# Padding of the second half's expert slot regions moved from the end of routing to an early fill of the whole slot buffer on the GpSimd queue

A Trainium2 kernel in raw Bass, reviewed for correctness before it was run.

## The reference

~~~python
import numpy as np
import jax
import jax.numpy as jnp
def _softmax(x, axis=-1):
    return jax.nn.softmax(x, axis=axis)
def _gelu(x):
    return jax.nn.gelu(x, approximate=True)
def _silu(x):
    return jax.nn.silu(x)
def _sigmoid(x):
    return jax.nn.sigmoid(x)
def _layernorm(x, axis=-1, eps=1e-05):
    m = jnp.mean(x, axis=axis, keepdims=True)
    v = jnp.var(x, axis=axis, keepdims=True)
    return (x - m) / jnp.sqrt(v + eps)
def _scatter_add(tgt, idx, src, axis=0):
    return tgt.at[idx].add(src)
def _segment_sum(src, seg, n):
    return jax.ops.segment_sum(src, seg, n)
kernel_name = 'mk_adj_ffn_d1_adj_r2_523c96'
def setup_inputs(seed: int=0):
    np.random.seed(seed)
    _w = jnp.asarray
    def _rec_inputs():
        import jax
        import jax.numpy as jnp
        _gk = jax.random.key(seed)
        x = 7.22e-05 + 1 * jax.random.normal(jax.random.fold_in(_gk, 1), (4096, 512), jnp.float32)
        _a = jax.random.bernoulli(jax.random.fold_in(_gk, 2), 0.00195312, (4096, 4096))
        _a = jnp.logical_or(_a, jnp.swapaxes(_a, -1, -2))
        _a = jnp.logical_or(_a, jnp.eye(4096, dtype=bool))
        _af = _a.astype(jnp.float32)
        adj = _af
        return (x, adj)
    x, adj = _rec_inputs()
    def _L0_gnn_setup():
        import jax, jax.numpy as jnp
        import numpy as np
        N = 4096
        D = 512
        key = jax.random.key(seed)
        ks = jax.random.split(key, 13)
        w_scale = 1.0 / np.sqrt(D)
        inp = {'query': jax.random.normal(ks[0], (N, D), dtype=jnp.float32), 'key': jax.random.normal(ks[1], (N, D), dtype=jnp.float32), 'value': jax.random.normal(ks[2], (N, D), dtype=jnp.float32), 'adj_matrix': jax.random.randint(ks[3], (N, N), 0, 2).astype(jnp.float32), 'Wq': jax.random.normal(ks[4], (D, D), dtype=jnp.float32) * w_scale, 'bq': jax.random.normal(ks[5], (D,), dtype=jnp.float32) * 0.01, 'Wk': jax.random.normal(ks[6], (D, D), dtype=jnp.float32) * w_scale, 'bk': jax.random.normal(ks[7], (D,), dtype=jnp.float32) * 0.01, 'Wv': jax.random.normal(ks[8], (D, D), dtype=jnp.float32) * w_scale, 'bv': jax.random.normal(ks[9], (D,), dtype=jnp.float32) * 0.01, 'Wm': jax.random.normal(ks[10], (D, D), dtype=jnp.float32) * w_scale, 'bm': jax.random.normal(ks[11], (D,), dtype=jnp.float32) * 0.01}
        return inp
    _L0_gnn_all = _L0_gnn_setup()
    _L0_gnn_in = {k: v for k, v in _L0_gnn_all.items() if k in ('key', 'value', 'Wq', 'bq', 'Wk', 'bk', 'Wv', 'bv', 'Wm', 'bm')}
    del _L0_gnn_all
    def _L0_ffn_setup():
        import jax, jax.numpy as jnp
        import numpy as np
        IN_DIM = 512
        OUT_DIM = 512
        NUM_EXPERTS = 8
        TOP_K = 2
        key = jax.random.key(seed)
        ks = jax.random.split(key, 5)
        s = 1.0 / np.sqrt(IN_DIM)
        x = jax.random.normal(ks[0], (4, 1024, IN_DIM), dtype=jnp.float32)
        Wg = jax.random.uniform(ks[1], (IN_DIM, NUM_EXPERTS), jnp.float32, -s, s)
        bg = jnp.zeros((NUM_EXPERTS,), jnp.float32)
        We = jax.random.uniform(ks[2], (NUM_EXPERTS, OUT_DIM, IN_DIM), jnp.float32, -s, s)
        be = jax.random.uniform(ks[3], (NUM_EXPERTS, OUT_DIM), jnp.float32, -s, s)
        return {'x': x, 'Wg': Wg, 'bg': bg, 'We': We, 'be': be}
    _L0_ffn_all = _L0_ffn_setup()
    _L0_ffn_in = {k: v for k, v in _L0_ffn_all.items() if k in ('Wg', 'bg', 'We', 'be')}
    del _L0_ffn_all
    return {'x': x, 'adj': adj, 'L0_gnn_key': _L0_gnn_in['key'], 'L0_gnn_value': _L0_gnn_in['value'], 'L0_gnn_Wq': _L0_gnn_in['Wq'], 'L0_gnn_bq': _L0_gnn_in['bq'], 'L0_gnn_Wk': _L0_gnn_in['Wk'], 'L0_gnn_bk': _L0_gnn_in['bk'], 'L0_gnn_Wv': _L0_gnn_in['Wv'], 'L0_gnn_bv': _L0_gnn_in['bv'], 'L0_gnn_Wm': _L0_gnn_in['Wm'], 'L0_gnn_bm': _L0_gnn_in['bm'], 'L0_ffn_Wg': _L0_ffn_in['Wg'], 'L0_ffn_bg': _L0_ffn_in['bg'], 'L0_ffn_We': _L0_ffn_in['We'], 'L0_ffn_be': _L0_ffn_in['be']}
def reference(x, adj, L0_gnn_key, L0_gnn_value, L0_gnn_Wq, L0_gnn_bq, L0_gnn_Wk, L0_gnn_bk, L0_gnn_Wv, L0_gnn_bv, L0_gnn_Wm, L0_gnn_bm, L0_ffn_Wg, L0_ffn_bg, L0_ffn_We, L0_ffn_be):
    import jax
    import jax.numpy as jnp
    def _L0_gnn_ref(query, key, value, adj_matrix, Wq, bq, Wk, bk, Wv, bv, Wm, bm):
        import jax, jax.numpy as jnp
        import numpy as np
        N = 4096
        D = 512
        q = query @ Wq.T + bq
        k = key @ Wk.T + bk
        v = value @ Wv.T + bv
        scale = q.shape[0] ** 0.5
        scores = jnp.einsum('nd,md->nm', q, k) / scale
        adj_scores = scores * adj_matrix
        adj_scores = jnp.where(jnp.abs(adj_scores) < 1e-05, -1000000000.0, adj_scores)
        prob = jax.nn.softmax(adj_scores, axis=-1)
        x = jnp.einsum('nm,md->nd', prob, v)
        return x @ Wm.T + bm
    def _L0_ffn_ref(x, Wg, bg, We, be):
        import jax, jax.numpy as jnp
        import numpy as np
        IN_DIM = 512
        OUT_DIM = 512
        NUM_EXPERTS = 8
        TOP_K = 2
        gate = jax.nn.softmax(x @ Wg + bg, axis=-1)
        topk_vals, topk_idx = jax.lax.top_k(gate, TOP_K)
        onehot = jax.nn.one_hot(topk_idx, NUM_EXPERTS, dtype=gate.dtype)
        gate_sparse = jnp.einsum('bsk,bske->bse', topk_vals, onehot)
        gate_sparse = gate_sparse / jnp.sum(gate_sparse, axis=-1, keepdims=True)
        y = jnp.einsum('bsi,eoi->bseo', x, We) + be[None, None, :, :].transpose(0, 1, 2, 3)
        out = jnp.einsum('bseo,bse->bso', y, gate_sparse)
        return out
    x = x + _L0_gnn_ref(_layernorm(x, axis=-1), L0_gnn_key, L0_gnn_value, adj, L0_gnn_Wq, L0_gnn_bq, L0_gnn_Wk, L0_gnn_bk, L0_gnn_Wv, L0_gnn_bv, L0_gnn_Wm, L0_gnn_bm)
    x = x + _L0_ffn_ref(_layernorm(x, axis=-1)[None], L0_ffn_Wg, L0_ffn_bg, L0_ffn_We, L0_ffn_be)[0]
    return x
_drawn_inputs = setup_inputs
def setup_inputs(seed=0):
    import zlib
    import numpy as np
    out = dict(_drawn_inputs(seed))
    spreads = {'L0_ffn_bg': (0.0, 0.1)}
    factors = {'L0_gnn_bq': 8.0, 'L0_gnn_bk': 8.0, 'L0_ffn_be': 3.43}
    for name, (base, spread) in spreads.items():
        noise = np.random.default_rng([zlib.crc32(name.encode()), seed]).standard_normal(out[name].shape)
        drawn = base * np.exp(spread * noise) if base else spread * noise
        out[name] = jnp.asarray(drawn.astype(out[name].dtype))
    for name, factor in factors.items():
        out[name] = (out[name] * factor).astype(out[name].dtype)
    return out
~~~

## The kernel before

This version passed the check below.

Parts that the change does not touch are left out, as marked.

~~~python
from contextlib import ExitStack
import concourse.bass as bass
from concourse import mybir
F32 = mybir.dt.float32
F16 = mybir.dt.float16
U32 = mybir.dt.uint32
ALU = mybir.AluOpType
ACT = mybir.ActivationFunctionType
AX_X = mybir.AxisListType.X
P = 128
NEG = -1e9
THRESHOLD = 1e-5
EPS = 1e-5
WS = 16.0
def graph_attention_moe_kernel(nc, x, adj, keyT, valueT, Wq, bq, Wk, bk, Wv, bv, WmT, bm, Wg, bg, WeT, be, outs):
    N, D = x.shape
    E = WeT.shape[0]
    KC = D // P
    T = N // P
    GT = D // P
    G = T // GT
    GW = GT * P
    CW = 512
    C = N // CW
    MT = CW // P
    HALVES = len(outs)
    TH = T // HALVES
    NH = N // HALVES
    REGION = TH + 1
    DUMMY = E * REGION
    BLOCKS = (2 * NH + E * (P - 1)) // P
    SEQ = HALVES * BLOCKS
    TURN = 16
    LEAD = 31
    AHEAD = 2
    TOKS = 16
    ROW = D + 2
    RING = 8
    YB = 4
    BEHIND = 4
    ADJ, PTR, SB, LAG = 4, 4, 4, 2
    GATE_STEPS, PICK_STEPS, SLOT_STEPS = 9, 2, 5
    TURNS_AFTER = ((), (0, 1), (2, 3), ())
    TABLE_STEPS = 16
    assert TURN % RING == 0 and TURN == TOKS and SEQ - 2 * LEAD == TURN and (T % HALVES) == 0
    PIECES = 4
    WP = D // 2
    assert E * 2 == TH and E == C and CW == D
    PRIMED = 16
    SS = WS * float(N) ** 0.5
    assert D == 512 and GW == 512 and SS == 1024.0
    WORK = 17922
    ctx = ExitStack()
    with ctx:
        def sb(name, shape, dt):
            return ctx.enter_context(nc.sbuf_tensor(name, shape, dt))
        def sem(name):
            return ctx.enter_context(nc.semaphore(name))
        key_region = sb("key_region", [P, 2 * KC * N], F16)
        val_region = sb("val_region", [P, 2 * T * D], F16)
        work = sb("work", [P, WORK], F32)
        kT = key_region[:, :].rearrange("p (c h k n) -> p c h k n", c=C, h=2, k=KC)
        v = val_region[:, :].rearrange("p (h t d) -> p h t d", h=2, t=T)
        we = key_region[:, :].rearrange("p (e k c h w) -> p e k h c w", e=E, k=KC, c=2, h=2)
        we_parts = key_region[:, :].rearrange("p (i f) -> p i f", i=2 * E)
        raw = val_region[:, 0:8 * KC * D].bitcast(F32).rearrange("p (w k d) -> p w k d", w=4, k=KC)
        wq_raw, wk_raw, wv_raw, wmT_raw = (raw[:, i] for i in range(4))
        taken = [0]
        def carve(words):
            at = taken[0]
            taken[0] += words
            assert taken[0] <= WORK, taken
            return work[:, at:at + words]
        foldA = carve(KC * D).bitcast(F16).rearrange("p (h k d) -> p h k d", h=2, k=KC)
        foldV = carve(KC * D).bitcast(F16).rearrange("p (h k d) -> p h k d", h=2, k=KC)
        key_in = carve(KC * GW).rearrange("p (k n) -> p k n", k=KC)
        val_in = carve(KC * GW).rearrange("p (k n) -> p k n", k=KC)
        x_in = carve(GT * D).rearrange("p (t d) -> p t d", t=GT)
        vT = carve(KC * GW).bitcast(F16).rearrange("p (h k n) -> p h k n", h=2, k=KC)
        xnT = carve(KC * GW).bitcast(F16).rearrange("p (h k n) -> p h k n", h=2, k=KC)
# ... lines 81 to 107 left out
        is_spare = q1_words[0:1, BLOCKS * E + BLOCKS:BLOCKS * E + 2 * BLOCKS]
        assert BLOCKS * (E + 2) <= KC * P
        taken[0] = 0
        be_all = carve(E * D).rearrange("p (e d) -> p e d", e=E)
        tokT = carve(YB * KC * P).bitcast(F16).rearrange("p (b h k n) -> p b h k n", b=YB, h=2, k=KC)
        y_tmp = carve(2 * D).rearrange("p (b d) -> p b d", b=2)
        assert taken[0] <= 12288
        moe_words = val_region[:, :].bitcast(F32)
        y_out = moe_words[:, 0:RING * D].rearrange("p (b d) -> p b d", b=RING)
        tok_in = [work[:, at:at + ROW] for at in range(12288, 12288 + YB * ROW, ROW)]
        tok_in += [moe_words[:, at:at + ROW] for at in range(RING * D, RING * D + (TOKS - YB) * ROW, ROW)]
        row_last = moe_words[:, RING * D + (TOKS - YB) * ROW:RING * D + (TOKS - YB + 1) * ROW]
        assert len(tok_in) == TOKS and 12288 + YB * ROW <= 14848
        ident = sb("ident", [P, P], F32)
        ones = sb("ones", [P, P], F32)
# ... lines 123 to 144 left out
        row_sum_ws = sb("row_sum_ws", [P, 1], F32)
        inv_sum = sb("inv_sum", [P, 1], F32)
        iota_e = sb("iota_e", [P, E], F32)
        logits_hi = sb("logits_hi", [P, E], F32)
        logits = sb("logits", [P, E], F32)
        top8 = sb("top8", [P, 8], F32)
        top_idx = sb("top_idx", [P, 8], U32)
        top_idx_f = sb("top_idx_f", [P, 8], F32)
        gap = sb("gap", [P, 1], F32)
        egap = sb("egap", [P, 1], F32)
        den = sb("den", [P, 1], F32)
        gate = sb("gate", [P, 2], F32)
        pick = sb("pick", [P, 2, E], F32)
        picked = sb("picked", [P, E], F16)
        tri = sb("tri", [P, P], F32)
        tri_half = sb("tri_half", [P, P], F16)
        ones_half = sb("ones_half", [P, P], F16)
        row_ids = sb("row_ids", [P, TH], F32)
        pad_row = sb("pad_row", [P, ROW], F32)
        region_start = sb("region_start", [P, E], F32)
        next_slot = sb("next_slot", [P, E], F32)
        slot_of = sb("slot_of", [P, E], F32)
        slot_junk = sb("slot_junk", [P, E], F32)
        slots_f = sb("slots_f", [P, 2], F32)
        slots_u = sb("slots_u", [P, 2], U32)
        gate_last = sb("gate_last", [P, 2], F32)
        slots_last = sb("slots_last", [P, 2], U32)
        blocks_u = sb("blocks_u", [1, E], U32)
        blocks_f = [sb(f"blocks_f{i}", [1, E + E // 2], F32) for i in range(2)]
        region_gap = sb("region_gap", [1, E], F32)
        nd = sb("nd", [1, 1], F32)
        iota_k = sb("iota_k", [1, BLOCKS], F32)
        tab_f = sb("tab_f", [1, 2, BLOCKS], F32)
        pad_at = sb("pad_at", [1, HALVES, E], U32)
        run_start = sb("run_start", [1, BLOCKS], F32)
        tab_row = sb("tab_row", [1, HALVES * BLOCKS], U32)
        tab_expert = sb("tab_expert", [1, HALVES * BLOCKS], U32)
        tab_first = sb("tab_first", [1, HALVES * BLOCKS], U32)
        tok_ids = sb("tok_ids", [P, TURN], U32)
        tok_gates = sb("tok_gates", [P, TURN], F32)
        tok_id = lambda b: tok_ids[:, b:b + 1]
        tok_gate = lambda b: tok_gates[:, b:b + 1]
        ps = ctx.enter_context(nc.psum_tensor("ps", [P, 8, 512], F32))
        tr_bank = lambda i: ps[:, i % 4, :]
        mm_bank = lambda i: ps[:, 4 + i % 4, :]
        s_bank = lambda c: ps[:, c % SB, :]
        o_bank = ps[:, 4, :]
        o_last = ps[:, 3, :]
        gate_bank = ps[:, 6, 0:2 * E]
        rank_bank = ps[:, 6, 32:32 + E]
        count_bank = ps[:, 6, 48:48 + E]
        y_bank = lambda b: ps[:, b, :]
        tokT_bank = lambda b: ps[:, 5 + 2 * b, :]
        q_dram = nc.dram_tensor("q_scratch", (T, P, 2 * KC * P), F16, kind="Internal").ap()
        slots = [nc.dram_tensor(f"slots{h}", ((DUMMY + 1) * P, ROW), F32, kind="Internal").ap() for h in range(HALVES)]
        x_tiles = x.rearrange("(t p) d -> t p d", p=P)
        x_groups = x.rearrange("(t p) d -> p t d", p=P)
        keyT_v = keyT.rearrange("(k p) n -> p k n", p=P)
        valueT_v = valueT.rearrange("(k p) n -> p k n", p=P)
        adj_tiles = adj.rearrange("(t p) n -> t p n", p=P)
        out_tiles = [o.rearrange("(t p) d -> t p d", p=P) for o in outs]
        weT_parts = WeT.rearrange("e (a k p) (c o) -> (e a) p k c o", a=2, p=P, c=2)
        we_dram = nc.dram_tensor("we_halves", (2 * E, P, PIECES * 2 * WP), F16, kind="Internal").ap()
        wqk_loaded = [sem(f"wqk_loaded{o}") for o in range(KC)]
        wvm_loaded = sem("wvm_loaded")
        b_loaded = sem("b_loaded")
        consts_ready = sem("consts_ready")
# ... lines 212 to 261 left out
        inv_done = sem("inv_done")
        xc_done = sem("xc_done")
        x1_done = sem("x1_done")
        x1_stored = sem("x1_stored")
        piece_loaded = sem("piece_loaded")
        piece_hi = sem("piece_hi")
        piece_lo = sem("piece_lo")
        piece_stored = sem("piece_stored")
        we_loaded = [sem(f"we_loaded{e}") for e in range(E)]
        we_ready = sem("we_ready")
        pads_ready = sem("pads_ready")
        ystats_done = sem("ystats_done")
        ymom_done = sem("ymom_done")
        yvar_done = sem("yvar_done")
        yrstd_done = sem("yrstd_done")
        yn_done = sem("yn_done")
        row_hi = sem("row_hi")
        row_lo = sem("row_lo")
        ynT_loaded = sem("ynT_loaded")
        wg_hi = sem("wg_hi")
        wg_lo = sem("wg_lo")
        halves_ready = sem("halves_ready")
        gate_mm = sem("gate_mm")
        gate_step = sem("gate_step")
        egap_done = sem("egap_done")
        pick_step = sem("pick_step")
        rank_mm = sem("rank_mm")
        slot_step = sem("slot_step")
        gate_put = sem("gate_put")
        slotted = sem("slotted")
        tables_step = sem("tables_step")
        slots_reset = sem("slots_reset")
        tables_done = sem("tables_done")
        padded = [sem(f"padded{h}") for h in range(HALVES)]
        tok_loaded = [sem(f"tok_loaded{b}") for b in range(TOKS)]
        tok_meta = sem("tok_meta")
        tokT_mm = sem("tokT_mm")
        tokT_hi = sem("tokT_hi")
        tokT_lo = sem("tokT_lo")
        y_mm = sem("y_mm")
        y_biased = sem("y_biased")
        y_scaled = sem("y_scaled")
        y_added = [sem(f"y_added{b}") for b in range(RING)]
        is0 = lambda g: isinstance(g, int) and g == 0
        isl = lambda g, n: isinstance(g, int) and g == n - 1
        class Step:
            def __init__(self, first, turn=0, later=False):
                self.first, self.turn, self.later = first, turn, later
                self.middle = middle = LEAD <= first < SEQ - LEAD
                self.h = (first - LEAD) % 2 if middle else int(first >= LEAD)
                if middle:
                    k = (first - LEAD) // 2 + (0 if self.h else LEAD)
                else:
                    k = first if first < LEAD else first - BLOCKS
                at = k + self.h * BLOCKS
                self.at = at if is0(turn) else at + turn * (TURN // 2)
                self.b2, self.bank, self.b8, self.b16 = first % 2, first % YB, first % RING, first % TOKS
            def count(self, back=0):
                return self.turn * TURN + (self.first - back + 1)
            def uses(self, n, back=0):
                return self.turn * (TURN // n) + ((self.first - back) // n + 1)
            def added(self, back):
                return self.uses(RING, back) * 16 + PRIMED
            def has(self, back):
                return self.later or self.first >= back
            def ahead(self):
                return Step(self.first + AHEAD, self.turn)
# ... lines 329 to 336 left out
        def _(sp):
# ... lines 338 to 348 left out
            def load_group(g):
                sp.dma_start(val_in, valueT_v[:, :, bass.ds(g * GW, GW)]).then_inc(val_loaded, 16)
                sp.dma_start(x_in, x_groups[:, bass.ds(g * GT, GT), :]).then_inc(x_loaded, 16)
                sp.dma_start(key_in, keyT_v[:, :, bass.ds(g * GW, GW)]).then_inc(key_loaded, 16)
            load_group(0)
            with sp.Fori(0, G - 1) as g:
                sp.wait_ge(val_lo, g + 1)
                sp.dma_start(val_in, valueT_v[:, :, bass.ds(g * GW + GW, GW)]).then_inc(val_loaded, 16)
                sp.wait_ge(xnT_mm, g * GT + GT)
                sp.wait_ge(r_done, g * GT + GT)
                sp.dma_start(x_in, x_groups[:, bass.ds(g * GT + GT, GT), :]).then_inc(x_loaded, 16)
                sp.wait_ge(key_lo, g + 1)
                sp.dma_start(key_in, keyT_v[:, :, bass.ds(g * GW + GW, GW)]).then_inc(key_loaded, 16)
                sp.wait_ge(proj_lo, g * 8 + 8)
                sp.dma_start(q_dram[bass.ds(g * GT, GT)].rearrange("t p f -> p t f"),
                             q_out.rearrange("p t h k n -> p t (h k n)")).then_inc(q_stored, 16)
            sp.wait_ge(q_stored, 16 * (G - 1))
# ... lines 366 to 378 left out
            def residual_io(t, h):
                sp.wait_ge(x1_done, t + 1)
                settle()
                sp.dma_start(x_res, x_tiles[t + 1]).then_inc(xres_loaded, 16)
                sp.dma_start(out_tiles[h][t - h * TH], x1_out).then_inc(x1_stored, 16)
            def adjacency(t, c):
                sp.wait_ge(s_read, t * C + c - ADJ + 1)
                settle()
                sp.dma_start(adj_in[:, c % ADJ, :], adj_tiles[t, :, c * CW:(c + 1) * CW]).then_inc(adj_loaded[c % ADJ], 16)
            def turn_probs(t, c):
                sp.wait_ge(p_lo, t * C + c + 1)
                settle()
                if not (is0(t) and c < PTR):
                    sp.wait_ge(pv_mm, t * C + c - PTR + 1)
                settle()
                sp.dma_start_transpose(pT[:, c % PTR, :, :], p_split[:, c, :]).then_inc(pT_loaded[c % PTR], 16)
            def turn_rows(t):
                sp.wait_ge(row_lo, t + 1)
                settle()
                sp.dma_start_transpose(ynT, row_split).then_inc(ynT_loaded, 16)
            def attend_io(t, h=None, last=False):
                turn_probs(t - 1, 0)
                turn_probs(t - 1, 1)
                adjacency(t, 4)
                adjacency(t, 5)
                turn_probs(t - 1, 2)
                adjacency(t, 6)
                turn_probs(t - 1, 3)
                if h is not None:
                    residual_io(t - 2, h)
                adjacency(t, 7)
                for c in range(ADJ, C):
                    turn_probs(t - 1, c)
                    if not last and c < C - 1:
                        adjacency(t + 1, c - ADJ)
                    if c == 4 and h is not None:
                        turn_rows(t - 2)
                if not last:
                    sp.wait_ge(s_mm, t * C + C)
                    settle()
                    sp.dma_start(q_in, q_dram[t + 1]).then_inc(q_loaded, 16)
                    adjacency(t + 1, C - 1 - ADJ)
            def pad_regions(h):
                sp.wait_ge(tables_done, h + 1)
                for e in range(E):
                    at = sp.value_load(pad_at[0:1, h, e:e + 1], min_val=0, max_val=(DUMMY - 1) * P)
                    sp.dma_start(slots[h][bass.ds(at, P), :], pad_row[:, :]).then_inc(padded[h], 16)
            for c in range(ADJ, C):
                adjacency(0, c)
            for c in range(ADJ):
                adjacency(1, c)
            attend_io(1)
            with sp.Fori(2, TH + 2) as t:
                attend_io(t, 0)
            attend_io(TH + 2, 1)
            pad_regions(0)
            with sp.Fori(TH + 3, T - 1) as t:
                attend_io(t, 1)
            attend_io(T - 1, 1, last=True)
            for c in range(5):
                turn_probs(T - 1, c)
                if c == 3:
                    residual_io(T - 2, 1)
            for c in range(5, C):
                turn_probs(T - 1, c)
            turn_rows(T - 2)
            def load_block(st):
                if st.has(TOKS):
                    sp.wait_ge(tokT_mm, st.count(TOKS))
                    sp.wait_ge(tok_meta, st.count(TOKS))
                at = sp.value_load(tab_row[0:1, bass.ds(st.at, 1)], min_val=0, max_val=DUMMY * P)
                sp.dma_start(tok_in[st.b16], slots[st.h][bass.ds(at, P), :]).then_inc(tok_loaded[st.b16], 16)
            def expert_ready(e):
                sp.wait_ge(we_loaded[e], 48)
                sp.sem_inc(we_ready, 1)
            lead = lead_steps()
            sp.wait_ge(padded[0], 16 * E)
            for b in range(RING):
                sp.wait_ge(y_added[b], PRIMED)
            sp.wait_ge(slotted, 32 * TH)
            sp.wait_ge(bias_done, T)
            sp.wait_ge(s_mm, T * C)
            sp.wait_ge(p_lo, T * C)
            sp.wait_ge(tables_done, 1)
            for st in lead[:YB]:
                load_block(st)
            expert_ready(0)
            sp.wait_ge(pv_mm, T * C)
            load_block(lead[4])
            load_block(lead[5])
            sp.wait_ge(x1_done, T)
            sp.dma_start(out_tiles[1][TH - 1], x1_out).then_inc(x1_stored, 16)
            for st in lead[6:9]:
                load_block(st)
            expert_ready(1)
            sp.wait_ge(gate_mm, T - 1)
            turn_rows(T - 1)
            for st in lead[9:13]:
                load_block(st)
            expert_ready(2)
            for st in lead[13:16]:
                load_block(st)
            expert_ready(3)
            for st in lead[16:19]:
                load_block(st)
            expert_ready(4)
            for st in lead[19:21]:
                load_block(st)
            expert_ready(5)
            for st in lead[21:23]:
                load_block(st)
            expert_ready(6)
            load_block(lead[23])
            expert_ready(7)
            for st in lead[24:]:
                load_block(st)
            pad_regions(1)
            sp.wait_ge(slotted, 32 * T)
            sp.wait_ge(padded[1], 16 * E)
            for st in turn_steps(0) + tail_steps():
                load_block(st)
            for b in range(RING):
                sp.wait_ge(y_added[b], 16 * len(range(b, SEQ, RING)) + PRIMED)
        @block.gpsimd
        def _(pool):
            nc.gpsimd.memset(ident[:, :], 0.0).then_inc(ident_step, 1)
            pool.wait_ge(ident_step, 1)
            nc.gpsimd.affine_select(out=ident[:, :], in_=ident[:, :], compare_op=ALU.not_equal, fill=1.0, base=0,
                                    pattern=[[-1, P]], channel_multiplier=1).then_inc(consts_ready, 1)
            for e in range(E):
                last = nc.gpsimd.memset(iota_e[:, e:e + 1], float(e))
            last.then_inc(consts_ready, 1)
            nc.gpsimd.memset(neg_half[:, :], -0.5).then_inc(ident_step, 1)
            pool.wait_ge(ident_step, 2)
            nc.gpsimd.memset(tri[:, :], 1.0).then_inc(ident_step, 1)
            nc.gpsimd.memset(pad_row[:, :], 0.0).then_inc(ident_step, 1)
            pool.wait_ge(ident_step, 4)
            nc.gpsimd.affine_select(out=tri[:, :], in_=tri[:, :], compare_op=ALU.is_gt, fill=0.0, base=0,
                                    pattern=[[1, P]], channel_multiplier=-1).then_inc(pads_ready, 1)
            for dst, step, n, base, per_row in ((pad_row[:, D:D + 1], 0, 1, NH, 1), (row_ids[:, :], P, TH, 0, 1),
                                                (iota_k[:, :], 1, BLOCKS, 0, 0), (region_start[:, :], REGION * P, E, 0, 0)):
                nc.gpsimd.iota(dst, pattern=[[step, n]], base=base, channel_multiplier=per_row,
                               allow_small_or_imprecise_dtypes=True).then_inc(pads_ready, 1)
            pool.wait_ge(pads_ready, 5)
            for h in range(HALVES):
                for q in range(2):
                    part = slice(q * P // 2, (q + 1) * P // 2)
                    nc.gpsimd.dma_start(outs[h][NH + q * P // 2:NH + (q + 1) * P // 2, :], pad_row[part, 0:D]
                                        ).then_inc(y_added[4 * h + 2 * q], 16)
                    nc.gpsimd.dma_start(slots[h][DUMMY * P + q * P // 2:DUMMY * P + (q + 1) * P // 2, :], pad_row[part, :]
                                        ).then_inc(y_added[4 * h + 2 * q + 1], 16)
            with pool.Fori(0, G) as g:
                pool.wait_ge(var_done, g + 1)
                nc.gpsimd.tensor_tensor(rstd[:, :], var_eps[:, :], neg_half[:, :], ALU.pow).then_inc(rstd_done, 1)
            def settle():
                pool.sem_inc(wait_passed_pool, 1)
            def inverse_deviation(t):
                pool.wait_ge(yvar_done, t + 1)
                settle()
                nc.gpsimd.tensor_tensor(rstd[:, 0:1], var_eps[:, 0:1], neg_half[:, 0:1], ALU.pow).then_inc(yrstd_done, 1)
            def scatter_row(t, h, i):
                if i:
                    pool.wait_ge(slotted, t * 32 + 16)
                else:
                    pool.wait_ge(slot_step, t * SLOT_STEPS + SLOT_STEPS)
                settle()
                row = row_last if isl(t, T) else row_buf
                gates, where = (gate_last, slots_last) if isl(t, T) else (gate, slots_u)
                nc.gpsimd.tensor_copy(row[:, D + 1:D + 2], gates[:, i:i + 1]).then_inc(gate_put, 1)
                pool.wait_ge(gate_put, t * 2 + i + 1)
                settle()
                nc.gpsimd.indirect_dma_start(
                    out=slots[h], out_offset=bass.IndirectOffsetOnAxis(ap=where[:, i:i + 1], axis=0),
                    in_=row, in_offset=None).then_inc(slotted, 16)
            def scatter_rows(t, h):
                scatter_row(t, h, 0)
                scatter_row(t, h, 1)
            with pool.Fori(0, TH) as t:
                inverse_deviation(t)
                scatter_rows(t, 0)
            with pool.Fori(TH, T - 2) as t:
                inverse_deviation(t)
                scatter_rows(t, 1)
            inverse_deviation(T - 2)
            inverse_deviation(T - 1)
            def add_block(st):
                pool.wait_ge(y_scaled, st.count())
                settle()
                if st.has(1):
                    first = pool.value_load(tab_first[0:1, bass.ds(st.at, 1)], min_val=0, max_val=16)
                if st.has(BEHIND):
                    pool.wait_ge(y_added[(st.first - BEHIND) % RING], st.added(BEHIND))
                    settle()
                for back in (BEHIND // 2,) if st.middle else range(1, BEHIND):
                    if st.has(back):
                        pool.wait_ge(y_added[(st.first - back) % RING], first + (st.added(back) - 16))
                        settle()
                nc.gpsimd.indirect_dma_start(
                    out=outs[st.h], out_offset=bass.IndirectOffsetOnAxis(ap=tok_id(st.b16), axis=0),
                    in_=y_out[:, st.b8, :], in_offset=None, compute_op=ALU.add).then_inc(y_added[st.b8], 16)
            for b in range(RING):
                pool.wait_ge(y_added[b], PRIMED)
                settle()
            pool.wait_ge(x1_stored, 16 * TH)
            pool.wait_ge(tables_done, 1)
            for st in lead_steps():
                add_block(st)
                if st.first in (5, 6):
                    scatter_row(T - 2, 1, int(st.first == 6))
                if st.first in (11, 12):
                    scatter_row(T - 1, 1, int(st.first == 12))
            pool.wait_ge(x1_stored, 16 * T)
            pool.wait_ge(tables_done, 2)
            for back in range(1, BEHIND):
                pool.wait_ge(y_added[(LEAD - back) % RING], Step(LEAD - back).added(0))
            for st in turn_steps(0):
                add_block(st)
# ... lines 596 to 598 left out
        def _(act):
# ... lines 600 to 731 left out
            attend(2, True, True)
            with act.Fori(3, TH + 2) as t:
                attend(t, True, True, True)
            attend(TH + 2, True, stores=True)
            with act.Fori(TH + 3, T - 1) as t:
                attend(t, True)
            act.wait_ge(piece_stored, 16 * PIECES * 2 * E)
# ... lines 739 to 785 left out
        def _(dve):
# ... lines 787 to 834 left out
            def project(g, last=False):
# ... lines 836 to 856 left out
                dve.wait_ge(r_done, g * GT + GT)
                nc.vector.tensor_copy(r_all[:, bass.ds(g * GT, GT)], r_tmp[:, :]).then_inc(r_kept, 1)
                for j in range(KC):
                    dve.wait_ge(proj_hi, g * 8 + 4 + j + 1)
# ... lines 861 to 881 left out
            def row_consts(t):
                nc.vector.tensor_copy(r_cur[:, :], r_all[:, bass.ds(t, 1)]).then_inc(rcur_done, 1)
                dve.wait_ge(rcur_done, t + 1)
            def times_adj(t, c):
# ... lines 886 to 944 left out
            def route_low(t, h):
                dve.wait_ge(row_hi, t + 1)
                last = isl(t, T)
                nc.vector.tensor_copy(row_last[:, D:D + 1] if last else row_id, row_ids[:, bass.ds(t - h * TH, 1)])
                nc.vector.tensor_tensor(row_lo_part, row_last[:, 0:D] if last else yn, row_hi_part,
                                        ALU.subtract).then_inc(row_lo, 1)
# ... lines 951 to 963 left out
                step(nc.vector.scalar_tensor_tensor(logits[:, :], gate_bank[:, E:2 * E], 1.0 / WS, logits_hi[:, :],
                                                    ALU.mult, ALU.add))
                settle()
                step(nc.vector.max(top8[:, :], logits[:, :]))
                settle()
                step(nc.vector.max_index(top_idx[:, :], top8[:, :], logits[:, :]))
                step(nc.vector.tensor_copy(top_idx_f[:, :], top_idx[:, :]))
                step(nc.vector.tensor_tensor(gap[:, :], top8[:, 1:2], top8[:, 0:1], ALU.subtract))
            def route_gates(t):
                gates = gate_last if isl(t, T) else gate
                step = stepper(gate_step, t, GATE_STEPS, 6)
                dve.wait_ge(egap_done, t + 1)
                step(nc.vector.tensor_scalar(den[:, :], egap[:, :], 1.0, None, ALU.add))
                step(nc.vector.reciprocal(gates[:, 0:1], den[:, :]))
                step(nc.vector.tensor_tensor(gates[:, 1:2], gates[:, 0:1], egap[:, :], ALU.mult))
                step = stepper(pick_step, t, PICK_STEPS)
                nc.vector.tensor_scalar(pick[:, 0, :], iota_e[:, :], top_idx_f[:, 0:1], None, ALU.is_equal)
                step(nc.vector.tensor_scalar(pick[:, 1, :], iota_e[:, :], top_idx_f[:, 1:2], None, ALU.is_equal))
                step(nc.vector.tensor_tensor(picked[:, :], pick[:, 0, :], pick[:, 1, :], ALU.add))
            def route_slots(t):
                step = stepper(slot_step, t, SLOT_STEPS)
                dve.wait_ge(rank_mm, t + 1)
                step(nc.vector.tensor_tensor(slot_of[:, :], rank_bank, next_slot[:, :], ALU.add))
                for i in range(2):
                    step(nc.vector.tensor_tensor_reduce(out=slot_junk[:, :], in0=pick[:, i, :], in1=slot_of[:, :],
                                                        scale=1.0, scalar=0.0, op0=ALU.mult, op1=ALU.add,
                                                        accum_out=slots_f[:, i:i + 1]))
                step(nc.vector.tensor_tensor(next_slot[:, :], count_bank, next_slot[:, :], ALU.add))
                step(nc.vector.tensor_copy((slots_last if isl(t, T) else slots_u)[:, :], slots_f[:, :]))
            Z = E // 2
            row0 = slice(0, 1)
            def count_blocks(h):
                step = stepper(tables_step, h, TABLE_STEPS)
                nc.vector.tensor_copy(pad_at[row0, h, :], next_slot[row0, :])
                step(nc.vector.scalar_tensor_tensor(blocks_u[:, :], next_slot[row0, :], float(P - 1),
                                                    region_start[row0, :], ALU.add, ALU.subtract))
                step(nc.vector.tensor_scalar(blocks_u[:, :], blocks_u[:, :], 7, None, ALU.logical_shift_right))
                step(nc.vector.tensor_scalar(blocks_u[:, :], blocks_u[:, :], 1, None, ALU.max))
                for i in range(2):
                    nc.vector.memset(blocks_f[i][:, 0:Z], 0.0)
                step(nc.vector.tensor_copy(blocks_f[0][:, Z:], blocks_u[:, :]))
                nc.vector.tensor_scalar(region_gap[:, :], blocks_f[0][:, Z:], -1.0, float(REGION), ALU.mult, ALU.add)
            def sum_blocks(h):
                step = stepper(tables_step, h, TABLE_STEPS, 4)
                for i, back in enumerate((1, 2, 4)):
                    src, dst = blocks_f[i % 2], blocks_f[(i + 1) % 2]
                    step(nc.vector.tensor_tensor(dst[:, Z:], src[:, Z:], src[:, Z - back:Z - back + E], ALU.add))
                if h:
                    spare = nd[:, 0:1]
                    step(nc.vector.tensor_scalar(spare, blocks_f[1][:, Z + E - 1:Z + E], -1.0, float(BLOCKS), ALU.mult, ALU.add))
                    nc.vector.tensor_scalar(k_real[:, :], iota_k[:, :], spare, None, ALU.subtract)
                    step(nc.vector.tensor_scalar(blocks_f[0][:, Z:], blocks_f[1][:, Z:], spare, None, ALU.add))
            def spread_blocks(h):
                step = stepper(tables_step, h, TABLE_STEPS, 9 if h else 7)
                ends, k_of = (blocks_f[0], k_real) if h else (blocks_f[1], iota_k)
                per_step = lambda row: row.rearrange("p (a e) -> p a e", a=1).to_broadcast([1, BLOCKS, E])
                step(nc.vector.tensor_tensor(behind[:, :, :],
                                             iota_k[:, :].rearrange("p (b a) -> p b a", a=1).to_broadcast([1, BLOCKS, E]),
                                             per_step(ends[:, Z:]), ALU.is_ge))
                step(nc.vector.reduce_sum(tab_f[:, 1, :], behind[:, :, :], AX_X))
                step(nc.vector.tensor_tensor(behind[:, :, :], behind[:, :, :], per_step(region_gap[:, :]), ALU.mult))
                step(nc.vector.reduce_sum(tab_f[:, 0, :], behind[:, :, :], AX_X))
                step(nc.vector.tensor_tensor(tab_f[:, 0, :], tab_f[:, 0, :], k_of[:, :], ALU.add))
            def mark_blocks(h):
                step = stepper(tables_step, h, TABLE_STEPS, 14 if h else 12)
                if h:
                    step(nc.vector.tensor_scalar(is_spare[:, :], tab_f[:, 0, :], 0.0, None, ALU.is_lt))
                    step(nc.vector.tensor_scalar(tab_f[:, 0, :], tab_f[:, 0, :], 0.0, None, ALU.max))
                else:
                    step(nc.vector.tensor_scalar(is_spare[:, :], tab_f[:, 1, :], float(E), None, ALU.is_ge))
                    step(nc.vector.tensor_scalar(tab_f[:, 0, :], tab_f[:, 0, :], float(DUMMY), None, ALU.min))
                nc.vector.memset(run_start[:, 0:1], 0.0)
                step(nc.vector.tensor_tensor(run_start[:, 1:], tab_f[:, 1, 1:], tab_f[:, 1, 0:BLOCKS - 1], ALU.not_equal))
                if h:
                    step(nc.vector.tensor_tensor(run_start[:, 1:], run_start[:, 1:], is_spare[:, 0:BLOCKS - 1], ALU.max))
                    step(nc.vector.scalar_tensor_tensor(tab_f[:, 0, :], is_spare[:, :], float(DUMMY), tab_f[:, 0, :],
                                                        ALU.mult, ALU.add))
                else:
# ... lines 1042 to 1045 left out
                nc.vector.tensor_scalar(tab_expert[:, of_half], tab_f[:, 1, :], float(E - 1), None, ALU.min
                                        ).then_inc(tables_done, 1)
            def first_slots(h):
                if h:
                    dve.wait_ge(tables_done, h)
                nc.vector.tensor_copy(next_slot[:, :], region_start[:, :]).then_inc(slots_reset, 1)
                dve.wait_ge(slots_reset, h + 1)
            def piece_low(i, q):
# ... lines 1054 to 1118 left out
            first_slots(0)
            with dve.Fori(2, TH + 2) as t:
                attend(t, 0)
            attend(TH + 2, 1, counts=True)
            with dve.Fori(TH + 3, T - 1) as t:
                attend(t, 1)
            attend(T - 1, 1)
# ... lines 1126 to 1149 left out
            def block_bias(st):
                e = dve.value_load(tab_expert[0:1, bass.ds(st.at, 1)], min_val=0, max_val=E - 1)
                dve.wait_ge(y_mm, st.count())
                if st.has(2):
# ... lines 1154 to 1160 left out
            route_stats(T - 1)
            dve.wait_ge(tables_done, 1)
            for st in lead:
                block_lo(st.ahead())
# ... lines 1165 to 1186 left out
                if st.first == 14:
                    mark_blocks(1)
            dve.wait_ge(tables_done, 2)
            for st in turn_steps(0):
                block_lo(st.ahead())
# ... lines 1192 to 1197 left out
        def _(pe):
# ... lines 1199 to 1263 left out
            with pe.Fori(1, G) as g:
                project(g)
            assert C == G and not C % 2
            def scores(t, c):
                q = q_in
# ... lines 1269 to 1357 left out
            def multiply_block(st, waits):
                e = pe.value_load(tab_expert[0:1, bass.ds(st.at, 1)], min_val=0, max_val=E - 1)
                if waits:
                    pe.wait_ge(we_ready, e + 1)
# ... lines 1362 to 1367 left out
            for c in range(C):
                times_values(T - 1, c)
                if c == 6:
                    for st in lead[:AHEAD]:
                        turn_block(st)
            pe.wait_ge(tables_done, 1)
            for st in lead:
                turn_block(st.ahead())
# ... lines 1376 to 1384 left out
                if st.first == 10:
                    ranks(T - 1)
            pe.wait_ge(tables_done, 2)
            for st in turn_steps(0):
                turn_block(st.ahead())
# ... lines 1390 to 1394 left out
def kernel(x, adj, L0_gnn_key, L0_gnn_value, L0_gnn_Wq, L0_gnn_bq, L0_gnn_Wk, L0_gnn_bk, L0_gnn_Wv, L0_gnn_bv,
# ... lines 1396 to 1409 left out
    for name, a in laid_out.items():
        a = np.ascontiguousarray(a)
        arrays[f"in_{name}"] = a
        args.append(nc.dram_tensor(f"in_{name}", a.shape, mybir.dt.from_np(a.dtype), kind="ExternalInput").ap())
    halves, rows = 2, x.shape[0] // 2
    results = [nc.dram_tensor(f"out_{h}", (rows + P, x.shape[1]), mybir.dt.float32, kind="ExternalOutput").ap()
# ... lines 1416 to 1420 left out
~~~

## The change

The second half's slot buffer in DRAM is filled with pad rows ahead of time: seven 128-row blocks per projection group and five per attention tile of the first half, 136 blocks in all. GpSimd waits for the whole fill before it scatters the first real row of that half, so any slot no token claims already holds a zero row with gate 0 and a dummy token id. The eight pad writes between the lead blocks and the middle blocks then disappear from the sync engine's path. `pad_at` and `padded` shrink to serve the first half only.

~~~diff
--- before.py
+++ after.py
@@ -43,8 +43,10 @@
     TURNS_AFTER = ((), (0, 1), (2, 3), ())
     TABLE_STEPS = 16
     assert TURN % RING == 0 and TURN == TOKS and SEQ - 2 * LEAD == TURN and (T % HALVES) == 0
     PIECES = 4
+    FILL_GROUP, FILL_TILE = 7, 5
+    assert G * FILL_GROUP + TH * FILL_TILE == DUMMY
     WP = D // 2
     assert E * 2 == TH and E == C and CW == D
     PRIMED = 16
     SS = WS * float(N) ** 0.5
@@ -174,9 +176,9 @@
         region_gap = sb("region_gap", [1, E], F32)
         nd = sb("nd", [1, 1], F32)
         iota_k = sb("iota_k", [1, BLOCKS], F32)
         tab_f = sb("tab_f", [1, 2, BLOCKS], F32)
-        pad_at = sb("pad_at", [1, HALVES, E], U32)
+        pad_at = sb("pad_at", [1, 1, E], U32)
         run_start = sb("run_start", [1, BLOCKS], F32)
         tab_row = sb("tab_row", [1, HALVES * BLOCKS], U32)
         tab_expert = sb("tab_expert", [1, HALVES * BLOCKS], U32)
         tab_first = sb("tab_first", [1, HALVES * BLOCKS], U32)
@@ -291,9 +293,10 @@
         slotted = sem("slotted")
         tables_step = sem("tables_step")
         slots_reset = sem("slots_reset")
         tables_done = sem("tables_done")
-        padded = [sem(f"padded{h}") for h in range(HALVES)]
+        padded = sem("padded")
+        prefilled = sem("prefilled")
         tok_loaded = [sem(f"tok_loaded{b}") for b in range(TOKS)]
         tok_meta = sem("tok_meta")
         tokT_mm = sem("tokT_mm")
         tokT_hi = sem("tokT_hi")
@@ -417,22 +420,22 @@
                     sp.wait_ge(s_mm, t * C + C)
                     settle()
                     sp.dma_start(q_in, q_dram[t + 1]).then_inc(q_loaded, 16)
                     adjacency(t + 1, C - 1 - ADJ)
-            def pad_regions(h):
-                sp.wait_ge(tables_done, h + 1)
+            def pad_regions():
+                sp.wait_ge(tables_done, 1)
                 for e in range(E):
-                    at = sp.value_load(pad_at[0:1, h, e:e + 1], min_val=0, max_val=(DUMMY - 1) * P)
-                    sp.dma_start(slots[h][bass.ds(at, P), :], pad_row[:, :]).then_inc(padded[h], 16)
+                    at = sp.value_load(pad_at[0:1, 0, e:e + 1], min_val=0, max_val=(DUMMY - 1) * P)
+                    sp.dma_start(slots[0][bass.ds(at, P), :], pad_row[:, :]).then_inc(padded, 16)
             for c in range(ADJ, C):
                 adjacency(0, c)
             for c in range(ADJ):
                 adjacency(1, c)
             attend_io(1)
             with sp.Fori(2, TH + 2) as t:
                 attend_io(t, 0)
             attend_io(TH + 2, 1)
-            pad_regions(0)
+            pad_regions()
             with sp.Fori(TH + 3, T - 1) as t:
                 attend_io(t, 1)
             attend_io(T - 1, 1, last=True)
             for c in range(5):
@@ -451,9 +454,9 @@
             def expert_ready(e):
                 sp.wait_ge(we_loaded[e], 48)
                 sp.sem_inc(we_ready, 1)
             lead = lead_steps()
-            sp.wait_ge(padded[0], 16 * E)
+            sp.wait_ge(padded, 16 * E)
             for b in range(RING):
                 sp.wait_ge(y_added[b], PRIMED)
             sp.wait_ge(slotted, 32 * TH)
             sp.wait_ge(bias_done, T)
@@ -491,11 +494,9 @@
             load_block(lead[23])
             expert_ready(7)
             for st in lead[24:]:
                 load_block(st)
-            pad_regions(1)
             sp.wait_ge(slotted, 32 * T)
-            sp.wait_ge(padded[1], 16 * E)
             for st in turn_steps(0) + tail_steps():
                 load_block(st)
             for b in range(RING):
                 sp.wait_ge(y_added[b], 16 * len(range(b, SEQ, RING)) + PRIMED)
@@ -526,11 +527,16 @@
                     nc.gpsimd.dma_start(outs[h][NH + q * P // 2:NH + (q + 1) * P // 2, :], pad_row[part, 0:D]
                                         ).then_inc(y_added[4 * h + 2 * q], 16)
                     nc.gpsimd.dma_start(slots[h][DUMMY * P + q * P // 2:DUMMY * P + (q + 1) * P // 2, :], pad_row[part, :]
                                         ).then_inc(y_added[4 * h + 2 * q + 1], 16)
+            slot_blocks = slots[1].rearrange("(b p) f -> b p f", p=P)
+            def prefill(first, n):
+                for i in range(n):
+                    nc.gpsimd.dma_start(slot_blocks[first + i], pad_row[:, :]).then_inc(prefilled, 16)
             with pool.Fori(0, G) as g:
                 pool.wait_ge(var_done, g + 1)
                 nc.gpsimd.tensor_tensor(rstd[:, :], var_eps[:, :], neg_half[:, :], ALU.pow).then_inc(rstd_done, 1)
+                prefill(g * FILL_GROUP, FILL_GROUP)
             def settle():
                 pool.sem_inc(wait_passed_pool, 1)
             def inverse_deviation(t):
                 pool.wait_ge(yvar_done, t + 1)
@@ -554,9 +560,11 @@
                 scatter_row(t, h, 0)
                 scatter_row(t, h, 1)
             with pool.Fori(0, TH) as t:
                 inverse_deviation(t)
+                prefill(t * FILL_TILE + G * FILL_GROUP, FILL_TILE)
                 scatter_rows(t, 0)
+            pool.wait_ge(prefilled, 16 * DUMMY)
             with pool.Fori(TH, T - 2) as t:
                 inverse_deviation(t)
                 scatter_rows(t, 1)
             inverse_deviation(T - 2)
@@ -993,9 +1001,10 @@
             Z = E // 2
             row0 = slice(0, 1)
             def count_blocks(h):
                 step = stepper(tables_step, h, TABLE_STEPS)
-                nc.vector.tensor_copy(pad_at[row0, h, :], next_slot[row0, :])
+                if not h:
+                    nc.vector.tensor_copy(pad_at[row0, 0, :], next_slot[row0, :])
                 step(nc.vector.scalar_tensor_tensor(blocks_u[:, :], next_slot[row0, :], float(P - 1),
                                                     region_start[row0, :], ALU.add, ALU.subtract))
                 step(nc.vector.tensor_scalar(blocks_u[:, :], blocks_u[:, :], 7, None, ALU.logical_shift_right))
                 step(nc.vector.tensor_scalar(blocks_u[:, :], blocks_u[:, :], 1, None, ALU.max))
~~~

## The check

The check is the build for the chip, then a run in the instruction-level simulator with its race detector on. The run must end, and the outputs must be finite and agree with the reference within bounds. The ways it can end:

A. it passes
B. a data race: two accesses to the same memory (SBUF, PSUM or DRAM) that nothing orders, a PSUM bank conflict among them
C. a semaphore race: a wait that different increments can meet, or an increment or clear that is not ordered with a wait and can change what the wait sees
D. deadlock or hang: instructions wait on each other for ever, whether the build finds the cycle, the simulator stops, or the run times out
E. NaN or inf turns up in an output or on the way
F. wrong values: finite, but they differ from the reference by more than the check allows
G. a read of memory that was never written or still holds another tile's data, or an access out of bounds
H. the build refuses the kernel: no space, an operand or instruction that the hardware rules do not allow, or a check of the builder such as low-precision accumulation
I. the chip stops the program with an error

## The review, before the run

**Fill coverage.** BLOCKS is 39, SEQ 78, REGION 17 and DUMMY 136. The group loop writes blocks 0..55 (`g * 7 + i`). The tile loop writes 56..135 (`t * 5 + 56 + i`, at most 75+56+4). The view has 137 blocks, so all indices are in bounds. Block 136 is the dummy block from the setup DMAs, and nothing overlaps it.

**Fill source.** `pad_row` is complete before use (`pool.wait_ge(pads_ready, 5)`), and no visible line rewrites it. Columns 0..511 are 0, column 512 holds NH+p, and column 513 (the gate) is 0. Safe.

**Fill against scatter.** 136 DMAs of 16 give 2176. `pool.wait_ge(prefilled, 16 * DUMMY)` asks for exactly the total before `Fori(TH, T - 2)`, so no subset of increments can meet it. The half-1 scatters follow on the same engine, so the write-after-write order on `slots[1]` holds. Scatters in the earlier loop go to `slots[0]`, another tensor.

**Fill against block loads.** SP waits `slotted, 32 * T`. The half-1 increments among them come from scatters issued after the fill wait, so the data in `slots[1]` is ordered.

**Padding semantics.** Real rows overwrite pad rows and the rest stay pads. This equals the old write of 128 rows at `next_slot`.

**Half 0.** `pad_regions()` waits `tables_done, 1`, reads `pad_at[0:1, 0, e]` and reaches 16*8 on `padded`. The copy dropped from `count_blocks(1)` carried no increment, so `tables_step` counts are unchanged. The number of semaphores is unchanged.

**Deadlock.** The new wait depends only on DMAs already issued. No cycle found.

**Least trusted place: SP's read of the second half's table.** The old `pad_regions(1)` did more than write pads. It began with `sp.wait_ge(tables_done, h + 1)`, i.e. `tables_done` ≥ 2. The change removes that wait, and SP goes from the lead loads to `sp.wait_ge(slotted, 32 * T)` and then `load_block` for the middle steps. `load_block` executes `sp.value_load(tab_row[0:1, bass.ds(st.at, 1)], ...)`. PE, DVE and GpSimd all keep an explicit `wait_ge(tables_done, 2)` at this boundary; SP has none.

Step 31 is h=0, at=31, covered by the first table. Step 32 is h=1, k=0, at=39, the first entry that `mark_blocks(1)` produces. DVE calls that at the end of lead iteration 14.

The waits nearest the read are these:
- `slotted` = 1024 comes from GpSimd after its lead step 12. It depends on DVE's `route_slots(T - 1)`, which precedes the table computation. It says nothing about `mark_blocks(1)`.
- `tokT_mm` ≥ 32-16+1 = 17 comes from PE's `turn_block` of step 16, issued ahead in PE iteration 14, before that iteration's multiply. It does not depend on the second table.
- `tok_meta` ≥ 17 is step 16's metadata copy, whose writer is in the omitted lines. If it runs AHEAD=2 with the hi/lo split, it fires at the start of iteration 14 on its engine, before `mark_blocks(1)` ends. Only if it sits with step 16's bias or scale work would it imply, by engine order, that the table is finished.

The ahead placement looks likelier: the semaphore is declared right after `tok_loaded`, and its columns arrive with the token block. Then SP's read of `tab_row` and DVE's write of it have no order. The timing is close too, since both fall around iteration 14. An early read would take an unwritten word as a row address.

The old code was safe because the wait was hidden inside the pad helper. A direct `sp.wait_ge(tables_done, 2)` before the middle loads would restore the order.

Numerics and build: no new operand form beyond a GpSimd DMA to a loop-dependent DRAM block. SP already uses dynamic DRAM blocks.

Chances: A 27%, B 57%, C 2%, D 2%, E 1%, F 3%, G 5%, H 3%, I 0%.

Forecast: B.

## The result

The version failed with a data race.

~~~text
RaceCondition: Single-core race (core 0)
READ(tab_row) without proper synchronization with prior op WRITE(tab_row) which is DVE instruction #2830, but this READ is only synchronized with DVE instructions through #2821.
Prior Instruction I-7493 : DVE TensorScalarPtr wait:S[tables_step]>=35 out=[dt.uint32@tab_row_set+39:[[78, 1], [1, 39]]] in=[dt.float32@tab_f_set:[[78, 1], [1, 39]], 128] op0=AluOpType.mult reverse0=False op1=AluOpType.bypass reverse1=False apply_transpose=False is_tensor_scalar_addr=False is_scalar_tensor_tensor=False is_tensor_tensor_scan=False negate_second_output=False 
Current Instruction I-1379 :  SP TensorLoad wait:S[tok_meta]>=17 out=[R[SP_tmp_load_tab_row_1378]] in=[dt.uint32@tab_row_set+39:[[78, 1], [1, 1]]] 
~~~

## The repair

A later version passed the same check. Against the failing version:

~~~diff
--- before.py
+++ after.py
@@ -490,18 +490,19 @@
             expert_ready(5)
             for st in lead[21:23]:
                 load_block(st)
             expert_ready(6)
             load_block(lead[23])
             expert_ready(7)
             for st in lead[24:]:
                 load_block(st)
             sp.wait_ge(slotted, 32 * T)
+            sp.wait_ge(tables_done, 2)
             for st in turn_steps(0) + tail_steps():
                 load_block(st)
             for b in range(RING):
                 sp.wait_ge(y_added[b], 16 * len(range(b, SEQ, RING)) + PRIMED)
         @block.gpsimd
         def _(pool):
             nc.gpsimd.memset(ident[:, :], 0.0).then_inc(ident_step, 1)
             pool.wait_ge(ident_step, 1)
             nc.gpsimd.affine_select(out=ident[:, :], in_=ident[:, :], compare_op=ALU.not_equal, fill=1.0, base=0,
~~~

## Why

The fault is a wait that went out with the code around it. The old `pad_regions(h)` began with `sp.wait_ge(tables_done, h + 1)`. The call `pad_regions(1)` therefore made SP wait for `tables_done` ≥ 2 before the loop `for st in turn_steps(0) + tail_steps():`. The change drops that call, because the pads of the second half are now prefilled. The loads that follow still need the second half's table: `load_block` runs `sp.value_load(tab_row[0:1, bass.ds(st.at, 1)], ...)`.

The numbers in the message pick out the trip. LEAD is 31 and BLOCKS is 39. Step 31 has h = 0 and `at` = 31, so it reads the first table. Step 32 has h = 1, k = 0 and `at` = 39, which is the offset in `tab_row_set+39`. Its wait is `tok_meta` ≥ `st.count(TOKS)` = 32 − 16 + 1 = 17, the wait printed on the SP load. This is SP's first read of the second half's part of `tab_row`.

The write covers 39 words from offset 39 and waits for `tables_step` ≥ 35. That fits the end of `mark_blocks(1)`. The second half starts from 16, `mark_blocks(1)` starts its steps at 14, and five steps are visible in its h = 1 path: 16 + 14 + 5 = 35. The lines that hold the `tab_row` write and the body of `stepper` are left out, so this is a fit and not a full trace.

After the change these waits, among others, stand in front of that read:

- `tables_done` ≥ 1, which covers only the first half's table;
- `slotted` ≥ 1024, which comes from GpSimd's scatters and needs `route_slots`, not the finished table;
- `tokT_mm` ≥ 17 and `tok_meta` ≥ 17, which concern step 16's tokens.

None of them implies the end of `mark_blocks(1)`. The tool says so directly: through all its waits SP is ordered only after DVE instruction #2821, and the write is #2830.

The repair is one line, `sp.wait_ge(tables_done, 2)`, after the `slotted` wait. The second increment of `tables_done` hangs on the `tab_expert` write that closes `mark_blocks(1)`. In the version before the change the same wait value ordered the same reads, and that version passed. This is a cure: the read cannot be taken until the table is complete. The lead loads do not pay for it, since the wait stands after them. PE, DVE and GpSimd already had their own `wait_ge(tables_done, 2)`.

The rest of the change has nothing to do with the failure. The constants `FILL_GROUP` and `FILL_TILE`, `prefill`, the `prefilled` wait, the smaller `pad_at` and the single `padded` semaphore all stand unchanged in the version that passed.

Three things stay open. The writer of `tok_meta`, its engine and its place in that engine's stream are not shown. Which instruction #2821 is cannot be counted out. The report gives the missing order, and does not say whether the simulated read returned old or new words.

## On a chip

The harm would be real where the timing allows it: each engine runs its own instruction stream and only semaphores order them (the Trainium skill, "Trainium Architecture — The Big Picture"). If SP read its word of `tab_row` before DVE had written it, it would use whatever stood there as the block's row in `slots[1]` and could load the wrong tokens or use a bad address. Whether SP would ever get there first on a chip is not shown by any run above.

## The review in hindsight

The review was right in letter and in cause. The step that decided it was reading the deleted call for everything it did: "The old `pad_regions(1)` did more than write pads." It then compared engines ("PE, DVE and GpSimd all keep an explicit `wait_ge(tables_done, 2)` at this boundary; SP has none") and worked out step 32 with `at` = 39 and the waits of 17. The tool's message shows the 39 and, for `tok_meta`, the 17.

It also went through the waits nearest the read and asked what each one implies, which kept `slotted` from being taken for proof about the table. The one point it could not close, where `tok_meta` is incremented, lies in lines left out. It named both cases and what each would mean, and the result agrees with the one it called likelier. The line it proposed is the line the repair added. No real flaw.

## What to carry to other kernels

When a change deletes a helper call, list every wait inside the helper and ask which later instructions on that engine relied on it, besides the helper's own work. For a table built by one engine and read by several, check each reading engine for its own wait on the value that covers the part being read. A semaphore that counts other work of the same phase orders nothing about the table unless its increment is itself ordered after the completion of the table's write.
